# Moving the per-tile destination offsets and the spreading of the attention reciprocals from the Vector engine to the Scalar engine in the last phase

A Trainium2 kernel in raw Bass, reviewed for correctness before it was run.

## The reference

~~~python
import numpy as np
import jax
import jax.numpy as jnp
def _softmax(x, axis=-1):
    return jax.nn.softmax(x, axis=axis)
def _gelu(x):
    return jax.nn.gelu(x, approximate=True)
def _silu(x):
    return jax.nn.silu(x)
def _sigmoid(x):
    return jax.nn.sigmoid(x)
def _layernorm(x, axis=-1, eps=1e-05):
    m = jnp.mean(x, axis=axis, keepdims=True)
    v = jnp.var(x, axis=axis, keepdims=True)
    return (x - m) / jnp.sqrt(v + eps)
def _scatter_add(tgt, idx, src, axis=0):
    return tgt.at[idx].add(src)
def _segment_sum(src, seg, n):
    return jax.ops.segment_sum(src, seg, n)
kernel_name = 'mk_gps_d1_gnn_r8_9b27e5'
def setup_inputs(seed: int=0):
    np.random.seed(seed)
    _w = jnp.asarray
    def _rec_inputs():
        import jax
        import jax.numpy as jnp
        _gk = jax.random.key(seed)
        x = -0.0003713 + 1 * jax.random.normal(jax.random.fold_in(_gk, 1), (12500, 256), jnp.float32)
        src = jax.random.randint(jax.random.fold_in(_gk, 2), (200000,), 0, 12500, jnp.int32)
        dst = jax.random.randint(jax.random.fold_in(_gk, 3), (200000,), 0, 12500, jnp.int32)
        _o = jnp.argsort(dst, stable=True)
        src = src[_o]
        dst = dst[_o]
        edge_type_8 = jax.random.randint(jax.random.fold_in(_gk, 12), (200000,), 0, 8, jnp.int32)
        edge_weight = jax.random.uniform(jax.random.fold_in(_gk, 13), (200000,), jnp.float32, 0.0, 0.999999)
        return (x, src, dst, edge_type_8, edge_weight)
    x, src, dst, edge_type_8, edge_weight = _rec_inputs()
    def _L0_gnn_setup():
        import jax, jax.numpy as jnp
        import numpy as np
        N_NODES = 6250
        N_EDGES = 75000
        C_IN = 256
        C_OUT = 256
        N_REL = 8
        key = jax.random.key(seed)
        ks = jax.random.split(key, 7)
        x = jax.random.normal(ks[0], (N_NODES, C_IN), dtype=jnp.float32)
        edge_index = jax.random.randint(ks[1], (2, N_EDGES), 0, N_NODES, dtype=jnp.int64)
        edge_type = jax.random.randint(ks[2], (N_EDGES,), 0, N_REL, dtype=jnp.int64)
        edge_weight = jax.random.uniform(ks[3], (N_EDGES,), dtype=jnp.float32)
        weight = jax.random.normal(ks[4], (N_REL, C_IN, C_OUT), dtype=jnp.float32) * (1.0 / np.sqrt(C_IN))
        root = jax.random.normal(ks[5], (C_IN, C_OUT), dtype=jnp.float32) * (1.0 / np.sqrt(C_IN))
        bias = jnp.zeros((C_OUT,), dtype=jnp.float32)
        return {'x': x, 'edge_index': edge_index, 'edge_type': edge_type, 'edge_weight': edge_weight, 'weight': weight, 'root': root, 'bias': bias}
    _L0_gnn_all = _L0_gnn_setup()
    _L0_gnn_in = {k: v for k, v in _L0_gnn_all.items() if k in ('weight', 'root', 'bias')}
    del _L0_gnn_all
    def _L0_mix_setup():
        import jax, jax.numpy as jnp
        import numpy as np
        D_MODEL = 256
        NUM_HEADS = 8
        DEPTH = D_MODEL // NUM_HEADS
        B, L = (32, 512)
        def _feature_map(x):
            return jax.nn.elu(x) + 1.0
        key = jax.random.key(seed)
        ks = jax.random.split(key, 9)
        sc = 1.0 / np.sqrt(D_MODEL)
        return {'x': jax.random.normal(ks[0], (B, L, D_MODEL), dtype=jnp.float32), 'wq': jax.random.normal(ks[1], (D_MODEL, D_MODEL), dtype=jnp.float32) * sc, 'bq': jnp.zeros((D_MODEL,), dtype=jnp.float32), 'wk': jax.random.normal(ks[2], (D_MODEL, D_MODEL), dtype=jnp.float32) * sc, 'bk': jnp.zeros((D_MODEL,), dtype=jnp.float32), 'wv': jax.random.normal(ks[3], (D_MODEL, D_MODEL), dtype=jnp.float32) * sc, 'bv': jnp.zeros((D_MODEL,), dtype=jnp.float32), 'wo': jax.random.normal(ks[4], (D_MODEL, D_MODEL), dtype=jnp.float32) * sc, 'bo': jnp.zeros((D_MODEL,), dtype=jnp.float32)}
    _L0_mix_all = _L0_mix_setup()
    _L0_mix_in = {k: v for k, v in _L0_mix_all.items() if k in ('wq', 'bq', 'wk', 'bk', 'wv', 'bv', 'wo', 'bo')}
    del _L0_mix_all
    def _L0_ffn_setup():
        import jax, jax.numpy as jnp
        import numpy as np
        E, D, H, TOP_K = (6, 256, 256, 2)
        ROUTER_H = D // 2
        key = jax.random.key(seed)
        ks = jax.random.split(key, 12)
        s = 1.0 / np.sqrt(D)
        sh = 1.0 / np.sqrt(H)
        sr = 1.0 / np.sqrt(ROUTER_H)
        return {'features': jax.random.normal(ks[0], (8, 512, D), dtype=jnp.float32), 'router_w1': jax.random.uniform(ks[1], (D, ROUTER_H), jnp.float32, -s, s), 'router_b1': jnp.zeros((ROUTER_H,), jnp.float32), 'router_w2': jax.random.uniform(ks[2], (ROUTER_H, E), jnp.float32, -sr, sr), 'router_b2': jnp.zeros((E,), jnp.float32), 'expert_w1': jax.random.uniform(ks[3], (E, D, H), jnp.float32, -s, s), 'expert_b1': jnp.zeros((E, H), jnp.float32), 'expert_w2': jax.random.uniform(ks[4], (E, H, H), jnp.float32, -sh, sh), 'expert_b2': jnp.zeros((E, H), jnp.float32), 'expert_w3': jax.random.uniform(ks[5], (E, H, D), jnp.float32, -sh, sh), 'expert_b3': jnp.zeros((E, D), jnp.float32)}
    _L0_ffn_all = _L0_ffn_setup()
    _L0_ffn_in = {k: v for k, v in _L0_ffn_all.items() if k in ('router_w1', 'router_b1', 'router_w2', 'router_b2', 'expert_w1', 'expert_b1', 'expert_w2', 'expert_b2', 'expert_w3', 'expert_b3')}
    del _L0_ffn_all
    return {'x': x, 'src': src, 'dst': dst, 'edge_type_8': edge_type_8, 'edge_weight': edge_weight, 'L0_gnn_weight': _L0_gnn_in['weight'], 'L0_gnn_root': _L0_gnn_in['root'], 'L0_gnn_bias': _L0_gnn_in['bias'], 'L0_mix_wq': _L0_mix_in['wq'], 'L0_mix_bq': _L0_mix_in['bq'], 'L0_mix_wk': _L0_mix_in['wk'], 'L0_mix_bk': _L0_mix_in['bk'], 'L0_mix_wv': _L0_mix_in['wv'], 'L0_mix_bv': _L0_mix_in['bv'], 'L0_mix_wo': _L0_mix_in['wo'], 'L0_mix_bo': _L0_mix_in['bo'], 'L0_ffn_router_w1': _L0_ffn_in['router_w1'], 'L0_ffn_router_b1': _L0_ffn_in['router_b1'], 'L0_ffn_router_w2': _L0_ffn_in['router_w2'], 'L0_ffn_router_b2': _L0_ffn_in['router_b2'], 'L0_ffn_expert_w1': _L0_ffn_in['expert_w1'], 'L0_ffn_expert_b1': _L0_ffn_in['expert_b1'], 'L0_ffn_expert_w2': _L0_ffn_in['expert_w2'], 'L0_ffn_expert_b2': _L0_ffn_in['expert_b2'], 'L0_ffn_expert_w3': _L0_ffn_in['expert_w3'], 'L0_ffn_expert_b3': _L0_ffn_in['expert_b3']}
def reference(x, src, dst, edge_type_8, edge_weight, L0_gnn_weight, L0_gnn_root, L0_gnn_bias, L0_mix_wq, L0_mix_bq, L0_mix_wk, L0_mix_bk, L0_mix_wv, L0_mix_bv, L0_mix_wo, L0_mix_bo, L0_ffn_router_w1, L0_ffn_router_b1, L0_ffn_router_w2, L0_ffn_router_b2, L0_ffn_expert_w1, L0_ffn_expert_b1, L0_ffn_expert_w2, L0_ffn_expert_b2, L0_ffn_expert_w3, L0_ffn_expert_b3):
    import jax
    import jax.numpy as jnp
    def _L0_gnn_ref(x, edge_index, edge_type, edge_weight, weight, root, bias):
        import jax, jax.numpy as jnp
        import numpy as np
        N_NODES = 6250
        N_EDGES = 75000
        C_IN = 256
        C_OUT = 256
        N_REL = 8
        N, C = x.shape
        R = weight.shape[0]
        src, dst = (edge_index[0], edge_index[1])
        msg = x[src] * edge_weight[:, None]
        seg = edge_type * N + dst
        sums = jax.ops.segment_sum(msg, seg, num_segments=R * N)
        cnt = jax.ops.segment_sum(jnp.ones_like(edge_weight), seg, num_segments=R * N)
        h = sums / jnp.maximum(cnt, 1.0)[:, None]
        h = h.reshape(R, N, C)
        out = jnp.einsum('rnc,rco->no', h, weight)
        out = out + x @ root + bias
        return out
    def _L0_mix_ref(x, wq, bq, wk, bk, wv, bv, wo, bo):
        import jax, jax.numpy as jnp
        import numpy as np
        D_MODEL = 256
        NUM_HEADS = 8
        DEPTH = D_MODEL // NUM_HEADS
        B, L = (32, 512)
        def _feature_map(x):
            return jax.nn.elu(x) + 1.0
        b, l, _ = x.shape
        q = (x @ wq + bq).reshape(b, l, NUM_HEADS, DEPTH)
        k = (x @ wk + bk).reshape(b, l, NUM_HEADS, DEPTH)
        v = (x @ wv + bv).reshape(b, l, NUM_HEADS, DEPTH)
        q = _feature_map(q)
        k = _feature_map(k)
        kv = jnp.einsum('blhd,blhe->bhde', k, v)
        k_sum = jnp.sum(k, axis=1)
        qkv = jnp.einsum('blhd,bhde->blhe', q, kv)
        normalizer = jnp.einsum('blhd,bhd->blh', q, k_sum) + 1e-06
        out = qkv / normalizer[..., None]
        out = out.reshape(b, l, D_MODEL)
        return out @ wo + bo
    def _L0_ffn_ref(features, router_w1, router_b1, router_w2, router_b2, expert_w1, expert_b1, expert_w2, expert_b2, expert_w3, expert_b3):
        import jax, jax.numpy as jnp
        import numpy as np
        E, D, H, TOP_K = (6, 256, 256, 2)
        ROUTER_H = D // 2
        rh = jax.nn.relu(features @ router_w1 + router_b1)
        expert_logits = jax.nn.softmax(rh @ router_w2 + router_b2, axis=-1)
        top_w, top_i = jax.lax.top_k(expert_logits, TOP_K)
        routing_weights = jax.nn.softmax(top_w, axis=-1)
        h1 = jax.nn.relu(jnp.einsum('bsd,edh->bseh', features, expert_w1) + expert_b1)
        h2 = jax.nn.relu(jnp.einsum('bseh,ehf->bsef', h1, expert_w2) + expert_b2)
        expert_out = jnp.einsum('bsef,efo->bseo', h2, expert_w3) + expert_b3
        sel = jnp.take_along_axis(expert_out, top_i[:, :, :, None], axis=2)
        combined = jnp.sum(sel * routing_weights[..., None], axis=2)
        return combined
    edge_index = jnp.stack([src, dst])
    xn = _layernorm(x, axis=-1)
    x = x + _L0_gnn_ref(xn, edge_index, edge_type_8, edge_weight, L0_gnn_weight, L0_gnn_root, L0_gnn_bias) + _L0_mix_ref(xn[None], L0_mix_wq, L0_mix_bq, L0_mix_wk, L0_mix_bk, L0_mix_wv, L0_mix_bv, L0_mix_wo, L0_mix_bo)[0]
    x = x + _L0_ffn_ref(_layernorm(x, axis=-1)[None], L0_ffn_router_w1, L0_ffn_router_b1, L0_ffn_router_w2, L0_ffn_router_b2, L0_ffn_expert_w1, L0_ffn_expert_b1, L0_ffn_expert_w2, L0_ffn_expert_b2, L0_ffn_expert_w3, L0_ffn_expert_b3)[0]
    return x
_drawn_inputs = setup_inputs
def setup_inputs(seed=0):
    import zlib
    import numpy as np
    out = dict(_drawn_inputs(seed))
    spreads = {'L0_gnn_bias': (0.0, 0.1),
     'L0_mix_bq': (0.0, 0.8),
     'L0_mix_bk': (0.0, 0.8),
     'L0_mix_bv': (0.0, 0.1),
     'L0_mix_bo': (0.0, 0.1),
     'L0_ffn_router_b1': (0.0, 0.384),
     'L0_ffn_router_b2': (0.0, 0.1),
     'L0_ffn_expert_b1': (0.0, 0.8),
     'L0_ffn_expert_b2': (0.0, 0.524),
     'L0_ffn_expert_b3': (0.0, 0.1)}
    factors = {'L0_mix_wq': 8.0, 'L0_mix_wk': 8.0, 'L0_mix_wv': 6.899}
    for name, (base, spread) in spreads.items():
        noise = np.random.default_rng([zlib.crc32(name.encode()), seed]).standard_normal(out[name].shape)
        drawn = base * np.exp(spread * noise) if base else spread * noise
        out[name] = jnp.asarray(drawn.astype(out[name].dtype))
    for name, factor in factors.items():
        out[name] = (out[name] * factor).astype(out[name].dtype)
    return out
~~~

## The kernel before

This version passed the check below.

Parts that the change does not touch are left out, as marked.

~~~python
import concourse.bass as bass
from concourse import mybir
from concourse.alu_op_type import AluOpType as ALU
from contextlib import ExitStack
F32 = mybir.dt.float32
F32R = mybir.dt.float32r
I32 = mybir.dt.int32
ACT = mybir.ActivationFunctionType
AX = mybir.AxisListType
N, C, E, REL = 12500, 256, 200000, 8
HEADS, EXPERTS = 8, 6
P = 128
KC = C // P
NT = P
SUB = 4
NS = SUB * NT
SUPER = -(-N // NS)
TILES_N = -(-N // NT)
LAST_T = TILES_N - SUB * (SUPER - 1)
LAST_W = LAST_T * NT
LAST_ROWS = N - (TILES_N - 1) * NT
BT = 4
BE = BT * P
REAL_BLOCKS = -(-E // BE)
BLOCKS = 400
TILES = BLOCKS * BT
TROWS = SUB * SUPER
ROWS, LIN = 125, 1600
PART = LIN // 4
RANGE = 17
SIZES = (6, 6, 5)
PT = max(SIZES)
PARTS = SUB * len(SIZES)
SLOTS, BUFS = 6, 2
PAD = (RANGE + 1) * P
NOWHERE = 1.0e9
PLAIN = 4
GROWS, GH = 96, 32
AHEAD_W3 = {0: (3,), 1: (4,), 2: (5, 6), 3: (7, 8), 4: (9, 10), 5: (11,)}
SPLIT_AT = {0: (4,), 1: (5, 6), 2: (7, 8), 3: (9, 10), 4: (11,)}
KEYED = 9
KEY_BUFS = 3
WEIGHTS_AT = (2, 5, 9)
YB = 4
LN_EPS = 1e-5
DEN_EPS = 1e-6
def gps_layer(nc, x, src, dst, etype, ew, g_w, g_root, g_b, wq, bq, wk, bk, wv, bv, wo, bo,
              r_w1, r_b1, r_w2, r_b2, e_w1, e_b1, e_w2, e_b2, e_w3, e_b3, out):
    assert BLOCKS >= REAL_BLOCKS and E == ROWS * LIN and LAST_T == 2
    y_tab = nc.dram_tensor("y_tab", [N * REL, C], F32).ap()
    xt_tab = nc.dram_tensor("xt_tab", [SUPER, P, 2 * KC * NS], F32).ap()
    seg_tab = nc.dram_tensor("seg_tab", [E], F32).ap()
    etab = nc.dram_tensor("etab", [E + PAD, 3], F32).ap()
    x_tab = nc.dram_tensor("x_tab", [TILES_N * NT, C], F32).ap()
    dpad = nc.dram_tensor("dpad", [-(-E // P), P], I32).ap()
# ... lines 56 to 58 left out
    with whole:
        def sbuf(scope, name, shape, dt=F32):
            return scope.enter_context(nc.sbuf_tensor(name, shape, dt))
        def psum(scope, name, shape=(P, 512)):
            return scope.enter_context(nc.psum_tensor(name, list(shape), F32))
        def sem(name):
            return whole.enter_context(nc.semaphore(name))
# ... lines 66 to 83 left out
        with pa:
# ... lines 85 to 99 left out
            BC = 4
            LAST = BLOCKS - 3 * P
            FULL = E // BE - 3 * P
            REST = E - (E // BE) * BE
# ... lines 104 to 176 left out
            ETAB_AT, ETAB_ROWS = 80, 32
            M_BIAS, M_VMM, M_ROW, M_ENDS, M_WORST, M_FILL = 0, 1, 9, 10, 11, 12
            block = pa.enter_context(nc.Block())
            @block.sync
            def _(sp):
# ... lines 182 to 189 left out
                def store_x(s):
                    sp.wait_ge(xb_set, s + 1)
                    T = tiles_of(s)
# ... lines 193 to 254 left out
            def _(act):
# ... lines 256 to 272 left out
                def high(s):
# ... lines 274 to 276 left out
                    W = tiles_of(s) * NT
# ... lines 278 to 291 left out
                act.wait_ge(wkv_in, 32)
                act.activation(wkv_hi[:, :, :], wkv_raw[:, :, :], ACT.Copy).then_inc(wkv_hi_set, 1)
                for u in range(TILES_N):
                    s, t = u // SUB, u % SUB
# ... lines 296 to 299 left out
                    for b in range(YB):
# ... lines 301 to 305 left out
                        act.activation(yst[:, h, 2 * b:2 * b + 2, :],
                                       yb[(YB * u + b) % 3][:, :].rearrange("p (r n) -> p r n", r=2),
                                       ACT.Copy).then_inc(y_ev, 1)
                        if more and b == 1 and t == 0:
                            root_of_variance(s + 1)
# ... lines 311 to 313 left out
            def _(pool):
# ... lines 315 to 317 left out
                pool.affine_select(out=ident[:, :], in_=ident[:, :], compare_op=ALU.not_equal, fill=1.0,
                                   base=0, pattern=[[-1, P]], channel_multiplier=1).then_inc(ident_set, 1)
                pool.memset(rows_i[:, :, 3, :], -1).then_inc(pads_set, 1)
                pool.wait_ge(wr_in, 64)
# ... lines 322 to 325 left out
                for i, b in enumerate((g_b, bo)):
                    pool.dma_start(bgo_sb[:, i, :], b.rearrange("(a n) -> a n", a=1).to_broadcast([P, C])).then_inc(bgo_in, 16)
                for i, b in enumerate((bk, bv)):
                    pool.dma_start(bkv_sb[:, i * C:(i + 1) * C],
                                   b.rearrange("(a n) -> a n", a=1).to_broadcast([P, C])).then_inc(bkv_in, 16)
                pool.memset(ones[:, :], 1.0)
                pool.memset(one_c[:, :], 1.0)
# ... lines 333 to 339 left out
                pool.iota(bid[:, :], pattern=[[1, TILES]], base=0, channel_multiplier=0,
                          allow_small_or_imprecise_dtypes=True).then_inc(consts_set, 1)
                pool.memset(pad3[:, :, 0:1].bitcast(I32), 0)
                pool.memset(pad3[:, :, 2:3], 0.0).then_inc(pad3_set, 1)
# ... lines 344 to 354 left out
                with pool.If(disorder > 0):
                    uses = pool.alloc_register("brute_uses")
                    pool.reg_mov(uses, 1)
                    with pool.Fori(0, ROWS) as j:
# ... lines 359 to 361 left out
                        pool.dma_start(scan_f, seg_tab[bass.ds(j * LIN, LIN)].rearrange("(a n) -> a n", a=1)
                                       .to_broadcast([ROWS, LIN])).then_inc(brute_in, 16)
                pool.wait_ge(coef_set, 1)
                for i in range(4):
# ... lines 366 to 370 left out
            def _(dve):
# ... lines 372 to 390 left out
                def low(s):
                    W = tiles_of(s) * NT
                    for k in range(KC):
                        dve.wait_ge(hi_set, KC * s + k + 1)
                        dve.tensor_tensor(xhl[:, s % 2, 1, k, 0:W], tb[k][:, 0:W],
                                          xhl[:, s % 2, 0, k, 0:W].bitcast(F32), ALU.subtract).then_inc(lo_set, 1)
                def with_bias(s):
                    T = tiles_of(s)
                    dve.wait_ge(xn_ready, s + 1)
                    dve.tensor_tensor(xs[:, s % 2, 0:T, :], xs[:, s % 2, 0:T, :],
                                      out_bias[:, :].unsqueeze(1).to_broadcast([P, T, C]), ALU.add).then_inc(xb_set, 1)
                def relation(r):
                    two = (slice(None), slice(None), slice(2 * r, 2 * r + 2), slice(None))
                    dve.wait_ge(w_hi_set, r + 1)
                    dve.tensor_tensor(wr_lo[two], wr_raw[two], wr_hi[two].bitcast(F32), ALU.subtract).then_inc(w_split, 1)
                def turned(n, out_ap, in_ap):
                    dve.wait_ge(misc_full, n + 1)
# ... lines 408 to 448 left out
                def edges_of_nodes():
# ... lines 450 to 475 left out
                    dve.drain()
                    dve.tensor_scalar(lohi[:, 1:2], lohi[:, 1:2], -8388608.0, None, ALU.add).then_inc(row_ready, 1)
                def scan(r, part):
                    if part == 0:
# ... lines 480 to 553 left out
                def edges(u):
# ... lines 555 to 625 left out
                    if u == 30:
                        dve.wait_ge(misc_full, M_ROW + 1)
                        dve.tensor_copy(lo_row[:, :], misc[0:1, 0:TROWS])
                        dve.tensor_reduce(any_f[:, :], misc[0:1, P:P + TROWS], AX.X, ALU.max)
                        dve.tensor_copy(more_row[:, :], misc[0:1, P:P + TROWS]).then_inc(misc_free, 1)
                        dve.drain()
                        dve.tensor_copy(any_row[:, :], any_f[:, :])
# ... lines 633 to 760 left out
        with pc:
# ... lines 762 to 818 left out
            hot_r = sbuf(pc, "hot_r", [P, BUFS, PT, NT], F32R)
            with ExitStack() as px:
                xold = sbuf(px, "xold", [P, C])
                xhi = sbuf(px, "xhi", [P, C], F32R)
            row_hi = sbuf(pc, "row_hi", [P, BUFS, PT, C], F32R)
            tab = sbuf(pc, "tab", [P, 2, SUB, RANGE, 3])
            tab_i = tab[:, :, :, :, :].bitcast(I32)
            rel_w = sbuf(pc, "rel_w", [P, 2, SUB, RANGE])
            base_t = sbuf(pc, "base_t", [P, TILES_N])
            xtab = sbuf(pc, "xtab", [P, 3])
            xtab_i = xtab[:, :].bitcast(I32)
            xsel = sbuf(pc, "xsel", [P, NT], F32R)
            xrel = sbuf(pc, "xrel", [P, 1])
            with ExitStack() as ps:
                stage = [sbuf(ps, f"stage{i}", [P, EXPERTS, KC, C]) for i in range(2)]
            stage_q = xn[:, :, :].rearrange("p t c -> p (t c)").rearrange("p (a k n) -> p a k n", a=2, k=KC)
            h1_hi, h1_lo, h2_hi, h2_lo = (sbuf(pc, n, [P, KC, NS], F32R) for n in ("h1_hi", "h1_lo", "h2_hi", "h2_lo"))
            y = sbuf(pc, "y", [P, SUB, C])
            x1 = sbuf(pc, "x1", [P, SUB, C])
            acc = psum(pc, "acc", (P, SUB * C))
            NBANK = 5
# ... lines 840 to 865 left out
            M = len(loop_items)
            nth = {eng: sum(e == eng for _, _, e in loop_items) for eng in ("act", "dve")}
            mixed = {eng: sum(e == eng for _, _, e in first_items) for eng in ("act", "dve")}
            HIDDEN = 2 * EXPERTS * KC
# ... lines 870 to 874 left out
                return plan
            LOOP = layout(loop_items, 0, {"act": 0, "dve": 0})
            LAST_ONE = layout(last_items, 0, {"act": 0, "dve": 0})
            FIRST = layout(first_items, M - len(first_items), {e: nth[e] - mixed[e] for e in nth})
            order = [key for key in LOOP if key[0] in ("h1", "h2")]
            def nth_hidden(i, kind, e, m):
                return HIDDEN * i + order.index((kind, (e, m)))
            items_full = sem("items_full")
            emptied = {"act": sem("act_emptied"), "dve": sem("dve_emptied")}
            rden_ready, acc_full, x1_done = (sem(n) for n in ("rden_ready", "acc_full", "x1_done"))
            var_c, std_c, xn_c, d_ready, ex_ready, gap_ready, g2_ready, gate_ready = (
                sem(n) for n in ("var_c", "std_c", "xn_c", "d_ready", "ex_ready", "gap_ready", "g2_ready", "gate_ready"))
            y_ready, y_stored, xc_in, x1_in = (sem(n) for n in ("y_ready", "y_stored", "xc_in", "x1_in"))
            ft_hi_set, h_set, q_set = (sem(n) for n in ("ft_hi_set", "h_set", "q_set"))
            w_in = [sem(f"w{i}_in") for i in range(3)]
            b3_zero, b3_hi_set = (sem(n) for n in ("b3_zero", "b3_hi_set"))
            wqr_in, wqr_hi_set, wqr_split = (sem(n) for n in ("wqr_in", "wqr_hi_set", "wqr_split"))
            xk_in = [sem(f"xk_in{i}") for i in range(2)]
            key_proj, key_z, key_e, key_f, key_sum, kv_set = (
                sem(n) for n in ("key_proj", "key_z", "key_e", "key_f", "key_sum", "kv_set"))
            KEY_SUM, KEY_BANKS = 2, (3, 4, 0)
            w_hi_set, w_split_c, small_c = (sem(n) for n in ("ew_hi_set", "ew_split", "small_c"))
            sel_ready, hi_ready, lo_ready, portion_used = (
                sem(n) for n in ("sel_ready", "hi_ready", "lo_ready", "portion_used"))
            tab_in = [sem(f"tab_in{i}") for i in range(2)]
            rows_in = [sem(f"rows_in{g}") for g in range(SLOTS)]
            xtab_in, xold_in, xrows_in, xrows_split, xsum_done, xnew_set, xnew_out, base_set, x_tab_done, xsum_free = (
                sem(n) for n in ("xtab_in", "xold_in", "xrows_in", "xrows_split", "xsum_done", "xnew_set", "xnew_out",
                                 "base_set", "x_tab_done", "xsum_free"))
            def tiles(plan):
                return LAST_T if plan is LAST_ONE else SUB
            def full(i, plan, kind, arg):
                return (i + 1) * M + plan[kind, arg][1]
            def done(i, plan, kind, arg):
                _, _, eng, c = plan[kind, arg]
                return emptied[eng], (i + 1) * nth[eng] + c
            def parts(n):
                return PARTS if n < SUPER - 1 else LAST_T * len(SIZES)
            def portions_before(n, p):
                return PARTS * n + p + SLOTS
            def tables_free(eng, n, p):
                if PARTS * n + p >= BUFS:
                    eng.wait_ge(portion_used, portions_before(n, p) - BUFS + 1)
            def plain_before(n, p):
                return PLAIN * n + min(p, PLAIN)
# ... lines 920 to 939 left out
            def _(sp):
# ... lines 941 to 956 left out
                def load_table(n):
                    if n >= 2:
                        sp.wait_ge(portion_used, portions_before(n - 1, 0))
                    for t in range(SUB):
                        start = sp.value_load(lo_row[0:1, SUB * n + t:SUB * n + t + 1], min_val=0, max_val=E + P)
                        sp.dma_start(tab[:, n % 2, t, :, :].rearrange("p k c -> p (k c)"),
                                     etab[bass.ds(start, RANGE * P), :].rearrange("(p k) c -> p (k c)", k=RANGE)
                                     ).then_inc(tab_in[n % 2], 16)
                def load_xk(d):
                    if d >= 2:
# ... lines 967 to 987 left out
                sp.wait_ge(w_split_c, 3)
                sp.wait_ge(x_tab_done, 1)
                load_x1(0)
                for s in range(SUPER - 2):
# ... lines 992 to 1005 left out
                sp.wait_ge(y_stored, 16 * (SUPER + 2))
            @block.gpsimd
            def _(pool):
                xarrivals, xturns, xstores = (pool.alloc_register(f"leftover_{r}") for r in ("arrivals", "turns", "stores"))
                pool.reg_mov(xarrivals, 16)
                pool.reg_mov(xstores, 16)
                pool.reg_mov(xturns, 1)
                pool.iota(base_t[:, :], pattern=[[NT, TILES_N]], base=0, channel_multiplier=0,
                          allow_small_or_imprecise_dtypes=True).then_inc(base_set, 1)
                def count(register):
                    return pool.snap(register, min_val=1, max_val=1 << 24)
                def rows(out_ap, idx_ap, signal):
                    pool.indirect_dma_start(out=out_ap, out_offset=None, in_=y_tab[:, :],
                                            in_offset=bass.IndirectOffsetOnAxis(ap=idx_ap, axis=0)
                                            ).then_inc(signal, 16)
                def leftover(n, i):
                    start = pool.value_load(lo_row[0:1, bass.ds(n, 1)], min_val=0, max_val=E + P)
                    edge = pool.snap(start + RANGE * P + i * P).with_bounds(min_val=0, max_val=E + PAD - P)
                    row = pool.snap(n * P).with_bounds(min_val=0, max_val=(TILES_N - 1) * NT)
                    pool.dma_start(xtab[:, :], etab[bass.ds(edge, P), :]).then_inc(xtab_in, 16)
                    pool.dma_start(xold[:, :], x_tab[bass.ds(row, P), :]).then_inc(xold_in, 16)
                    arrived = count(xarrivals)
                    pool.wait_ge(xtab_in, arrived)
                    pool.reg_add(xarrivals, xarrivals, 16)
                    rows(xring[:, :], xtab_i[:, 0:1], xrows_in)
                    turn = count(xturns)
                    pool.wait_ge(xnew_set, turn)
                    pool.reg_add(xturns, xturns, 1)
                    pool.dma_start(x_tab[bass.ds(row, P), :], xold[:, :]).then_inc(xnew_out, 16)
                    stored = count(xstores)
                    pool.wait_ge(xnew_out, stored)
                    pool.reg_add(xstores, xstores, 16)
                def portion(n, p):
                    if p == 0:
                        pool.wait_ge(tab_in[n % 2], 16 * SUB * (n // 2 + 1))
                    pool.wait_ge(portion_used, portions_before(n, p) - SLOTS + 1)
                    for q, (t, k) in enumerate(tiles_of_portion(p)):
# ... lines 1043 to 1049 left out
            def _(act):
                def take(i, plan, kind, arg):
                    act.wait_ge(items_full, full(i, plan, kind, arg))
                    return bank[plan[kind, arg][0]]
                def gone(last):
                    last.then_inc(emptied["act"], 1)
                def queries(i, plan):
                    for m in range(KC):
                        b = take(i, plan, "q", m)
                        act.activation(eq[:, m, :], b[:, 0:NS], ACT.Exp, bias=bias_t[:, BQ + m:BQ + m + 1])
                        act.activation(b[:, 0:NS], b[:, 0:NS], ACT.Relu, bias=bias_t[:, BQ + m:BQ + m + 1]).then_inc(q_set, 1)
                def high(n, p):
                    if p >= parts(n):
                        return
                    act.wait_ge(tab_in[n % 2], 16 * SUB * (n // 2 + 1))
                    act.wait_ge(rows_in[p % SLOTS], 16 * gathers(n, p))
                    tables_free(act, n, p)
                    for q, (t, k) in enumerate(tiles_of_portion(p)):
                        last = act.activation(row_hi[:, p % BUFS, q, :], ring[:, p % SLOTS, q, :],
                                              ACT.Copy, scale=tab[:, n % 2, t, k, 2:3])
                    last.then_inc(hi_ready, 1)
                def iteration(i, plan):
                    T = tiles(plan)
                    W = T * NT
                    more = plan is LOOP
                    def hidden(kind, e, m):
# ... lines 1076 to 1078 left out
                        act.activation(dest[:, m, 0:W], b[:, 0:W], ACT.Relu, bias=bias)
                        act.activation(b[:, 0:W], b[:, 0:W], ACT.Relu, bias=bias).then_inc(h_set, 1)
                    act.wait_ge(var_c, i + 1)
                    act.activation(std[:, 0:T], mv[:, 0:T, 1], ACT.Sqrt, bias=eps_ln[:, :]).then_inc(std_c, 1)
                    if more:
                        queries(i, plan)
                    for k in range(KC):
                        act.wait_ge(items_full, full(i, plan, "ft", k))
                        act.activation(ft_hi[:, k, 0:W], bank[plan["ft", k][0]][:, 0:W], ACT.Copy).then_inc(ft_hi_set, 1)
                    b = take(i, plan, "rh", 0)
                    gone(act.activation(rh[:, 0:W], b[:, 0:W], ACT.Relu, bias=bias_t[:, RB1:RB1 + 1]))
# ... lines 1090 to 1093 left out
                    for e in range(EXPERTS):
                        for m in range(KC):
                            hidden("h2", e, m)
                        if e + 1 < EXPERTS:
                            for m in range(KC):
                                hidden("h1", e + 1, m)
                        if e == 0:
                            act.wait_ge(gap_ready, i + 1)
                            act.activation(rw[:, 1, 0:T], gap[:, 0:T], ACT.Exp).then_inc(g2_ready, 1)
                        if e == 1:
                            gone(act.activation(gate_t[:, 0:W], take(i, plan, "gt", 0)[0:GROWS, 0:W], ACT.Copy))
                        for p in SPLIT_AT.get(e, ()) if more else ():
                            high(i + 1, p)
                act.dma_start(wo_sb[:, :, :], wo.rearrange("(k p) n -> p k n", p=P)).then_inc(small_c, 16)
                act.dma_start(rb2_sb[:, :], r_b2.rearrange("(a n) -> a n", a=1).to_broadcast([P, EXPERTS])).then_inc(small_c, 16)
                act.dma_start(rw2_sb[:, :], r_w2).then_inc(small_c, 16)
                act.wait_ge(b3_zero, 1)
                for h in range(GROWS // GH):
                    act.dma_start(b3_raw[h * GH:h * GH + EXPERTS, :], e_b3).then_inc(small_c, 16)
                act.wait_ge(wqr_in, 32)
                act.activation(wqr_hi[:, :, :, :], stage_q, ACT.Copy).then_inc(wqr_hi_set, 1)
                act.wait_ge(small_c, 96)
                act.activation(b3_sb[:, :], b3_raw[:, :], ACT.Copy).then_inc(b3_hi_set, 1)
                def key_parts(v):
                    act.wait_ge(key_z, v + 1)
                    if v >= 2:
                        act.wait_ge(key_sum, v - 1)
                    z = zv[:, v % KEY_BUFS, 0:KC, 0:P]
                    act.activation(ek[:, v % KEY_BUFS, :].rearrange("p (k n) -> p k n", k=KC), z, ACT.Exp)
                    act.activation(kf[:, v % 2, :].rearrange("p (k n) -> p k n", k=KC), z, ACT.Relu).then_inc(key_e, 1)
                for p in range(PARTS):
                    if p < KEYED:
                        for j, v in enumerate(keys_of(p)):
                            key_parts(v)
                            if p > PLAIN and j == 2:
                                high(0, p - 1)
                    else:
                        if p == KEYED:
                            high(0, p - 1)
                        high(0, p)
                    if p == KEYED:
                        queries(-1, FIRST)
                        b = take(-1, FIRST, "kvt", 0)
                        gone(act.activation(kv_t[:, :, :], b[:, 0:KC * P].rearrange("p (k n) -> p k n", k=KC), ACT.Copy))
                    if p == KEYED + 1:
                        b = take(-1, FIRST, "kw", 0)
                        gone(act.activation(kw_sb[:, :, :], b[:, :].rearrange("p (k n) -> p k n", k=KC), ACT.Copy))
                    if p in WEIGHTS_AT:
                        j = WEIGHTS_AT.index(p)
                        act.wait_ge(w_in[j], 16 * (KC + (j == 0)))
                        if j == 0:
                            act.activation(rw1_hi[:, :, :], stage_r[:, :, :], ACT.Copy)
                        act.activation(w_hi[j][:, :, :, :], stage[j % 2][:, :, :, :], ACT.Copy).then_inc(w_hi_set, 1)
                for s in range(SUPER - 1):
                    iteration(s, LOOP)
                iteration(SUPER - 1, LAST_ONE)
            @block.vector
            def _(dve):
# ... lines 1152 to 1158 left out
                def leftover(n, i):
                    dve.wait_ge(xrows_in, dve.snap(xarrivals, min_val=16, max_val=1 << 24))
                    dve.tensor_tensor(xrel[:, :], xtab[:, 1:2], base_t[:, bass.ds(n, 1)], ALU.subtract)
                    dve.drain()
# ... lines 1163 to 1165 left out
                    dve.scalar_tensor_tensor(out=xlo[:, :], in0=xring[:, :], scalar=xtab[:, 2:3],
                                             in1=xhi[:, :].bitcast(F32), op0=ALU.mult, op1=ALU.subtract
                                             ).then_inc(xrows_split, 1)
                    dve.wait_ge(xold_in, dve.snap(xarrivals, min_val=16, max_val=1 << 24))
                    dve.reg_add(xarrivals, xarrivals, 16)
                    dve.wait_ge(xsum_done, dve.snap(xturns, min_val=1, max_val=1 << 24))
                    dve.reg_add(xturns, xturns, 1)
                    dve.tensor_tensor(xold[:, :], bank[0][:, 0:C], xold[:, :], ALU.add).then_inc(xnew_set, 1)
                    dve.drain()
                dve.wait_ge(base_set, 1)
                leftovers(dve, leftover)
                dve.sem_inc(xsum_free, 1)
# ... lines 1178 to 1191 left out
                    for k in range(KC):
                        dve.wait_ge(q_set, KC * (i + 1) + k + 1)
                        gone(dve.scalar_tensor_tensor(out=qf[:, k, :], in0=eq[:, k, :], scalar=1.0,
                                                      in1=bank[plan["q", k][0]][:, 0:NS], op0=ALU.min, op1=ALU.add))
                def denominators(i, plan):
                    b = take(i, plan, "den", 0)
                    gone(dve.tensor_scalar(rden[:, :, :].rearrange("p t h -> p (t h)"), b[:, 0:SUB * HEADS], DEN_EPS, None,
                                           ALU.add))
                    dve.drain()
                    dve.reciprocal(rden[:, :, :], rden[:, :, :])
                    dve.drain()
                    dve.tensor_copy(rden_c[:, :, :].rearrange("p t (h d) -> p (t h) d", h=HEADS),
                                    rden[:, :, :].rearrange("p t h -> p (t h)").unsqueeze(2)
                                    .to_broadcast([P, SUB * HEADS, C // HEADS])).then_inc(rden_ready, 1)
                def attention(i, plan):
                    for k in range(KC):
                        b = take(i, plan, "rd", k)
                        gone(dve.tensor_tensor(qf[:, k, :], qf[:, k, :], b[:, 0:NS], ALU.mult))
                def tables(n):
                    dve.wait_ge(tab_in[n % 2], 16 * SUB * (n // 2 + 1))
                    for t in range(SUB):
                        dve.tensor_scalar(rel_w[:, n % 2, t, :], tab[:, n % 2, t, :, 1], float(n * NS + t * NT), None,
                                          ALU.subtract)
                    dve.drain()
                def weighted(n, p):
                    if p >= parts(n):
                        return
                    tables_free(dve, n, p)
                    for q, (t, k) in enumerate(tiles_of_portion(p)):
                        last = dve.tensor_scalar(sel[:, p % BUFS, q, :], iota_w[:, :], rel_w[:, n % 2, t, k:k + 1],
                                                 tab[:, n % 2, t, k, 2:3], ALU.is_equal, ALU.mult)
                    last.then_inc(sel_ready, 1)
                def one_hot(n, p):
                    if p >= parts(n):
                        return
                    tables_free(dve, n, p)
                    (t, k), size = tiles_of_portion(p)[0], len(tiles_of_portion(p))
                    dve.tensor_tensor(hot_r[:, p % BUFS, 0:size, :], ramp[:, 0:NT].unsqueeze(1).to_broadcast([P, size, NT]),
                                      rel_w[:, n % 2, t, k:k + size].unsqueeze(2).to_broadcast([P, size, NT]), ALU.is_equal)
# ... lines 1231 to 1248 left out
                def logits(i, plan):
                    T = tiles(plan)
# ... lines 1251 to 1257 left out
                    dve.tensor_tensor(lg[:, 0:T, :], lg[:, 0:T, :], by_expert(lmax[:, 0:T], EXPERTS),
                                      ALU.subtract).then_inc(d_ready, 1)
                def best_two(i, plan):
                    T = tiles(plan)
# ... lines 1262 to 1283 left out
                def gates(i, plan):
                    T = tiles(plan)
# ... lines 1286 to 1300 left out
                    dve.tensor_tensor(gate3[:, 0:T, 2 * GH:2 * GH + 8], gate[:, 0:T, :], gate3[:, 0:T, 0:8].bitcast(F32),
                                      ALU.subtract).then_inc(gate_ready, 1)
                    dve.drain()
                def sums_and_statistics(i, T):
                    dve.wait_ge(x1_in, 32 * (i + 1) if i < SUPER - 1 else 32 * i + 16)
                    for h in range(T // 2):
                        dve.wait_ge(acc_full, 2 * i + h + 1)
                        dve.tensor_tensor(x1[:, 2 * h:2 * h + 2, :], acc[:, 2 * h * C:2 * (h + 1) * C].rearrange("p (t c) -> p t c", t=2),
                                          x1[:, 2 * h:2 * h + 2, :], ALU.add).then_inc(x1_done, 1)
                        dve.drain()
                        for t in (2 * h, 2 * h + 1):
# ... lines 1312 to 1324 left out
                def iteration(i, plan):
                    T = tiles(plan)
                    W = T * NT
# ... lines 1328 to 1349 left out
                    for e in range(EXPERTS):
# ... lines 1351 to 1382 left out
                        if e == 1:
                            dve.drain()
                            for h in range(T // 2):
                                b = take(i, plan, "b3", h)
                                gone(dve.tensor_tensor(y[:, 2 * h:2 * h + 2, :],
                                                       b[:, :].rearrange("p (t c) -> p t c", t=2),
                                                       y[:, 2 * h:2 * h + 2, :], ALU.add))
                        for p in coming[1:]:
                            low_rows(i + 1, p)
                        if more and e == EXPERTS - 3:
                            if i + 2 < SUPER:
                                tables(i + 2)
                        if e == EXPERTS - 1:
                            dve.drain()
                            dve.sem_inc(y_ready, 1)
                def key_value(v):
                    dve.wait_ge(key_proj, v + 1)
                    if v >= KEY_BUFS:
                        dve.wait_ge(key_sum, v - KEY_BUFS + 1)
                    dve.tensor_tensor(zv[:, v % KEY_BUFS, :, 0:P], bank[KEY_BANKS[v % KEY_BUFS]][:, :].rearrange("p (k n) -> p k n", k=2 * KC),
                                      bkv_sb[:, :].rearrange("p (k n) -> p k n", k=2 * KC), ALU.add).then_inc(key_z, 1)
# ... lines 1404 to 1407 left out
                def key_sums():
                    dve.wait_ge(key_sum, TILES_N)
                    kv_part = bank[KEY_SUM]
                    for k in range(KC):
                        dve.tensor_tensor(kv_bd[:, k, :], kv_part[:, k * (P + 1):k * (P + 1) + P], head_mask[:, :], ALU.mult)
                        last = dve.tensor_scalar(ksum_h[:, k, :], head_mask[:, ::C // HEADS],
                                                 kv_part[:, k * (P + 1) + P:(k + 1) * (P + 1)], None, ALU.mult)
                    last.then_inc(kv_set, 1)
                dve.memset(zv[:, :, :, :], 1.0)
                tables(0)
                for p in range(PARTS):
                    if p < KEYED:
                        for j, v in enumerate(keys_of(p)):
                            key_value(v)
                            if v:
                                key_features(v - 1)
                            if p and j == 0:
                                (weighted if p - 1 < PLAIN else one_hot)(0, p - 1)
                            if p > PLAIN and j == 4:
# ... lines 1427 to 1438 left out
                    if p == KEYED + 2:
                        attention(-1, FIRST)
                    if p in WEIGHTS_AT:
                        j = WEIGHTS_AT.index(p)
                        dve.wait_ge(w_hi_set, j + 1)
                        if j == 0:
                            dve.tensor_tensor(rw1_lo[:, :, :], stage_r[:, :, :], rw1_hi[:, :, :].bitcast(F32), ALU.subtract)
                        dve.tensor_tensor(w_lo[j][:, :, :, :], stage[j % 2][:, :, :, :], w_hi[j][:, :, :, :].bitcast(F32),
                                          ALU.subtract).then_inc(w_split_c, 1)
                tables(1)
                prepare(1, 0)
                prepare(1, 1)
                sums_and_statistics(0, SUB)
                for s in range(SUPER - 1):
                    iteration(s, LOOP)
                iteration(SUPER - 1, LAST_ONE)
            @block.tensor
            def _(pe):
                pe.sem_inc(items_full, M - len(first_items))
# ... lines 1458 to 1460 left out
                def leftover(n, i):
                    turn = pe.snap(xturns, min_val=1, max_val=1 << 24)
                    pe.wait_ge(xrows_split, turn)
                    pe.reg_add(xturns, xturns, 1)
                    pe.matmul(bank[0][:, 0:C], xsel[:, :], xhi[:, :], start=True, stop=False)
                    pe.matmul(bank[0][:, 0:C], xsel[:, :], xlo[:, :], start=False, stop=True).then_inc(xsum_done, 1)
                leftovers(pe, leftover)
                pe.wait_ge(xsum_free, 1)
                def give(i, plan, kind, arg):
                    b = plan[kind, arg][0]
# ... lines 1471 to 1476 left out
                def filled(last):
                    last.then_inc(items_full, 1)
                def in_parts(out_ap, hi, lo, src_hi, src_lo, more=False, begin=True):
                    parts = [(a(k), b(k)) for k in range(KC) for a, b in ((hi, src_hi), (hi, src_lo), (lo, src_hi))]
                    for i, (a, b) in enumerate(parts):
# ... lines 1482 to 1490 left out
                def root(i, plan):
                    for t in range(SUB):
                        if plan is LOOP and t % 2 == 0:
                            pe.wait_ge(x1_done, 2 * i + t // 2 + 1)
                        nodes = slice(t * NT, (t + 1) * NT)
                        last = in_parts(sums(t), lambda k: xc[:, 0, k, nodes], lambda k: xc[:, 1, k, nodes],
# ... lines 1497 to 1507 left out
                def spread(i, plan):
                    for k in range(KC):
                        b = give(i, plan, "rd", k)
                        pe.wait_ge(rden_ready, i + 2)
                        for t in range(SUB):
                            last = pe.transpose(b[:, t * NT:(t + 1) * NT],
# ... lines 1514 to 1538 left out
                def close_sum(i, plan):
                    pe.wait_ge(*done(i, plan, "rd", KC - 1))
                    for t in range(SUB):
# ... lines 1542 to 1544 left out
                        if t % 2 == 1:
                            last.then_inc(acc_full, 1)
                def iteration(i, plan):
                    more = plan is LOOP
                    T = tiles(plan)
                    W = T * NT
# ... lines 1551 to 1675 left out
_INS = ["x", "src", "dst", "edge_type_8", "edge_weight", "L0_gnn_weight", "L0_gnn_root", "L0_gnn_bias",
# ... lines 1677 to 1680 left out
def kernel(**inputs):
# ... lines 1682 to 1687 left out
    for name in _INS:
        a = _np.ascontiguousarray(inputs[name])
        arrays[f"in_{name}"] = a
        args.append(nc.dram_tensor(f"in_{name}", a.shape, _mybir.dt.from_np(a.dtype), kind="ExternalInput").ap())
    args.append(nc.dram_tensor("out_0", (12500, 256), _mybir.dt.float32, kind="ExternalOutput").ap())
# ... lines 1693 to 1696 left out
~~~

## The change

The Vector engine is the busy engine of the last phase, so two small jobs move to the Scalar engine. `tables(n)` now computes `rel_w` as an Identity activation whose bias is a negative tile offset from a new iota table `neg_t`. `by_feature(i)` copies each head's reciprocal across its features into `rden_c`. New semaphores `rel_set`, `rden_set` and `neg_set` carry the hand-overs, and `weighted` reads the existing `ramp` in place of `iota_w`.

~~~diff
--- before.py
+++ after.py
@@ -824,8 +824,9 @@
             tab = sbuf(pc, "tab", [P, 2, SUB, RANGE, 3])
             tab_i = tab[:, :, :, :, :].bitcast(I32)
             rel_w = sbuf(pc, "rel_w", [P, 2, SUB, RANGE])
             base_t = sbuf(pc, "base_t", [P, TILES_N])
+            neg_t = sbuf(pc, "neg_t", [P, TROWS])
             xtab = sbuf(pc, "xtab", [P, 3])
             xtab_i = xtab[:, :].bitcast(I32)
             xsel = sbuf(pc, "xsel", [P, NT], F32R)
             xrel = sbuf(pc, "xrel", [P, 1])
@@ -880,9 +881,9 @@
             def nth_hidden(i, kind, e, m):
                 return HIDDEN * i + order.index((kind, (e, m)))
             items_full = sem("items_full")
             emptied = {"act": sem("act_emptied"), "dve": sem("dve_emptied")}
-            rden_ready, acc_full, x1_done = (sem(n) for n in ("rden_ready", "acc_full", "x1_done"))
+            rden_set, rel_set, rden_ready, acc_full, x1_done = (sem(n) for n in ("rden_set", "rel_set", "rden_ready", "acc_full", "x1_done"))
             var_c, std_c, xn_c, d_ready, ex_ready, gap_ready, g2_ready, gate_ready = (
                 sem(n) for n in ("var_c", "std_c", "xn_c", "d_ready", "ex_ready", "gap_ready", "g2_ready", "gate_ready"))
             y_ready, y_stored, xc_in, x1_in = (sem(n) for n in ("y_ready", "y_stored", "xc_in", "x1_in"))
             ft_hi_set, h_set, q_set = (sem(n) for n in ("ft_hi_set", "h_set", "q_set"))
@@ -897,11 +898,11 @@
             sel_ready, hi_ready, lo_ready, portion_used = (
                 sem(n) for n in ("sel_ready", "hi_ready", "lo_ready", "portion_used"))
             tab_in = [sem(f"tab_in{i}") for i in range(2)]
             rows_in = [sem(f"rows_in{g}") for g in range(SLOTS)]
-            xtab_in, xold_in, xrows_in, xrows_split, xsum_done, xnew_set, xnew_out, base_set, x_tab_done, xsum_free = (
+            xtab_in, xold_in, xrows_in, xrows_split, xsum_done, xnew_set, xnew_out, base_set, neg_set, x_tab_done, xsum_free = (
                 sem(n) for n in ("xtab_in", "xold_in", "xrows_in", "xrows_split", "xsum_done", "xnew_set", "xnew_out",
-                                 "base_set", "x_tab_done", "xsum_free"))
+                                 "base_set", "neg_set", "x_tab_done", "xsum_free"))
             def tiles(plan):
                 return LAST_T if plan is LAST_ONE else SUB
             def full(i, plan, kind, arg):
                 return (i + 1) * M + plan[kind, arg][1]
@@ -1011,8 +1012,10 @@
                 pool.reg_mov(xstores, 16)
                 pool.reg_mov(xturns, 1)
                 pool.iota(base_t[:, :], pattern=[[NT, TILES_N]], base=0, channel_multiplier=0,
                           allow_small_or_imprecise_dtypes=True).then_inc(base_set, 1)
+                pool.iota(neg_t[:, :], pattern=[[-NT, TROWS]], base=0, channel_multiplier=0,
+                          allow_small_or_imprecise_dtypes=True).then_inc(neg_set, 1)
                 def count(register):
                     return pool.snap(register, min_val=1, max_val=1 << 24)
                 def rows(out_ap, idx_ap, signal):
                     pool.indirect_dma_start(out=out_ap, out_offset=None, in_=y_tab[:, :],
@@ -1057,8 +1060,19 @@
                     for m in range(KC):
                         b = take(i, plan, "q", m)
                         act.activation(eq[:, m, :], b[:, 0:NS], ACT.Exp, bias=bias_t[:, BQ + m:BQ + m + 1])
                         act.activation(b[:, 0:NS], b[:, 0:NS], ACT.Relu, bias=bias_t[:, BQ + m:BQ + m + 1]).then_inc(q_set, 1)
+                def by_feature(i):
+                    act.wait_ge(rden_set, i + 2)
+                    act.activation(rden_c[:, :, :].rearrange("p t (h d) -> p (t h) d", h=HEADS),
+                                   rden[:, :, :].rearrange("p t h -> p (t h)").unsqueeze(2)
+                                   .to_broadcast([P, SUB * HEADS, C // HEADS]), ACT.Copy).then_inc(rden_ready, 1)
+                def tables(n):
+                    act.wait_ge(tab_in[n % 2], 16 * SUB * (n // 2 + 1))
+                    for t in range(SUB):
+                        last = act.activation(rel_w[:, n % 2, t, :], tab[:, n % 2, t, :, 1], ACT.Identity,
+                                              bias=neg_t[:, SUB * n + t:SUB * n + t + 1])
+                    last.then_inc(rel_set, 1)
                 def high(n, p):
                     if p >= parts(n):
                         return
                     act.wait_ge(tab_in[n % 2], 16 * SUB * (n // 2 + 1))
@@ -1101,10 +1115,14 @@
                             act.wait_ge(gap_ready, i + 1)
                             act.activation(rw[:, 1, 0:T], gap[:, 0:T], ACT.Exp).then_inc(g2_ready, 1)
                         if e == 1:
                             gone(act.activation(gate_t[:, 0:W], take(i, plan, "gt", 0)[0:GROWS, 0:W], ACT.Copy))
+                        if more and e == 1:
+                            by_feature(i)
                         for p in SPLIT_AT.get(e, ()) if more else ():
                             high(i + 1, p)
+                        if more and e == EXPERTS - 3 and i + 2 < SUPER:
+                            tables(i + 2)
                 act.dma_start(wo_sb[:, :, :], wo.rearrange("(k p) n -> p k n", p=P)).then_inc(small_c, 16)
                 act.dma_start(rb2_sb[:, :], r_b2.rearrange("(a n) -> a n", a=1).to_broadcast([P, EXPERTS])).then_inc(small_c, 16)
                 act.dma_start(rw2_sb[:, :], r_w2).then_inc(small_c, 16)
                 act.wait_ge(b3_zero, 1)
@@ -1120,8 +1138,11 @@
                         act.wait_ge(key_sum, v - 1)
                     z = zv[:, v % KEY_BUFS, 0:KC, 0:P]
                     act.activation(ek[:, v % KEY_BUFS, :].rearrange("p (k n) -> p k n", k=KC), z, ACT.Exp)
                     act.activation(kf[:, v % 2, :].rearrange("p (k n) -> p k n", k=KC), z, ACT.Relu).then_inc(key_e, 1)
+                act.wait_ge(neg_set, 1)
+                tables(0)
+                tables(1)
                 for p in range(PARTS):
                     if p < KEYED:
                         for j, v in enumerate(keys_of(p)):
                             key_parts(v)
@@ -1137,8 +1158,9 @@
                         gone(act.activation(kv_t[:, :, :], b[:, 0:KC * P].rearrange("p (k n) -> p k n", k=KC), ACT.Copy))
                     if p == KEYED + 1:
                         b = take(-1, FIRST, "kw", 0)
                         gone(act.activation(kw_sb[:, :, :], b[:, :].rearrange("p (k n) -> p k n", k=KC), ACT.Copy))
+                        by_feature(-1)
                     if p in WEIGHTS_AT:
                         j = WEIGHTS_AT.index(p)
                         act.wait_ge(w_in[j], 16 * (KC + (j == 0)))
                         if j == 0:
@@ -1197,29 +1219,20 @@
                     b = take(i, plan, "den", 0)
                     gone(dve.tensor_scalar(rden[:, :, :].rearrange("p t h -> p (t h)"), b[:, 0:SUB * HEADS], DEN_EPS, None,
                                            ALU.add))
                     dve.drain()
-                    dve.reciprocal(rden[:, :, :], rden[:, :, :])
-                    dve.drain()
-                    dve.tensor_copy(rden_c[:, :, :].rearrange("p t (h d) -> p (t h) d", h=HEADS),
-                                    rden[:, :, :].rearrange("p t h -> p (t h)").unsqueeze(2)
-                                    .to_broadcast([P, SUB * HEADS, C // HEADS])).then_inc(rden_ready, 1)
+                    dve.reciprocal(rden[:, :, :], rden[:, :, :]).then_inc(rden_set, 1)
                 def attention(i, plan):
                     for k in range(KC):
                         b = take(i, plan, "rd", k)
                         gone(dve.tensor_tensor(qf[:, k, :], qf[:, k, :], b[:, 0:NS], ALU.mult))
-                def tables(n):
-                    dve.wait_ge(tab_in[n % 2], 16 * SUB * (n // 2 + 1))
-                    for t in range(SUB):
-                        dve.tensor_scalar(rel_w[:, n % 2, t, :], tab[:, n % 2, t, :, 1], float(n * NS + t * NT), None,
-                                          ALU.subtract)
-                    dve.drain()
                 def weighted(n, p):
                     if p >= parts(n):
                         return
+                    dve.wait_ge(rel_set, n + 1)
                     tables_free(dve, n, p)
                     for q, (t, k) in enumerate(tiles_of_portion(p)):
-                        last = dve.tensor_scalar(sel[:, p % BUFS, q, :], iota_w[:, :], rel_w[:, n % 2, t, k:k + 1],
+                        last = dve.tensor_scalar(sel[:, p % BUFS, q, :], ramp[:, 0:NT], rel_w[:, n % 2, t, k:k + 1],
                                                  tab[:, n % 2, t, k, 2:3], ALU.is_equal, ALU.mult)
                     last.then_inc(sel_ready, 1)
                 def one_hot(n, p):
                     if p >= parts(n):
@@ -1388,11 +1401,8 @@
                                                        b[:, :].rearrange("p (t c) -> p t c", t=2),
                                                        y[:, 2 * h:2 * h + 2, :], ALU.add))
                         for p in coming[1:]:
                             low_rows(i + 1, p)
-                        if more and e == EXPERTS - 3:
-                            if i + 2 < SUPER:
-                                tables(i + 2)
                         if e == EXPERTS - 1:
                             dve.drain()
                             dve.sem_inc(y_ready, 1)
                 def key_value(v):
@@ -1413,9 +1423,8 @@
                         last = dve.tensor_scalar(ksum_h[:, k, :], head_mask[:, ::C // HEADS],
                                                  kv_part[:, k * (P + 1) + P:(k + 1) * (P + 1)], None, ALU.mult)
                     last.then_inc(kv_set, 1)
                 dve.memset(zv[:, :, :, :], 1.0)
-                tables(0)
                 for p in range(PARTS):
                     if p < KEYED:
                         for j, v in enumerate(keys_of(p)):
                             key_value(v)
@@ -1444,9 +1453,8 @@
                         if j == 0:
                             dve.tensor_tensor(rw1_lo[:, :, :], stage_r[:, :, :], rw1_hi[:, :, :].bitcast(F32), ALU.subtract)
                         dve.tensor_tensor(w_lo[j][:, :, :, :], stage[j % 2][:, :, :, :], w_hi[j][:, :, :, :].bitcast(F32),
                                           ALU.subtract).then_inc(w_split_c, 1)
-                tables(1)
                 prepare(1, 0)
                 prepare(1, 1)
                 sums_and_statistics(0, SUB)
                 for s in range(SUPER - 1):
~~~

## The check

The check is the build for the chip, then a run in the instruction-level simulator with its race detector on. The run must end, and the outputs must be finite and agree with the reference within bounds. The ways it can end:

A. it passes
B. a data race: two accesses to the same memory (SBUF, PSUM or DRAM) that nothing orders, a PSUM bank conflict among them
C. a semaphore race: a wait that different increments can meet, or an increment or clear that is not ordered with a wait and can change what the wait sees
D. deadlock or hang: instructions wait on each other for ever, whether the build finds the cycle, the simulator stops, or the run times out
E. NaN or inf turns up in an output or on the way
F. wrong values: finite, but they differ from the reference by more than the check allows
G. a read of memory that was never written or still holds another tile's data, or an access out of bounds
H. the build refuses the kernel: no space, an operand or instruction that the hardware rules do not allow, or a check of the builder such as low-precision accumulation
I. the chip stops the program with an error

## The review, before the run

**`rel_w`, write to read.** ACT increments `rel_set` once per table, on the last of four activations. `high` already signals a group this way. `tables(0)` and `tables(1)` give 2, and `tables(i + 2)` in iteration i gives i+3. `dve.wait_ge(rel_set, n + 1)` matches for every n up to 24. `one_hot` has no wait, but the `weighted` calls for portions 0 to 3 of the same table precede it on DVE.

**`rel_w`, reuse.** `tables(i + 2)` overwrites the half that table i used. It first waits on `tab_in`. SP loads that table only after `portions_before(i + 1, 0)`, so PE has consumed every portion of table i and DVE has finished reading it. Safe.

**`tab` read by DVE.** DVE no longer waits on `tab_in`, yet `weighted` reads column 2. ACT waited on `tab_in` before raising `rel_set`, so the order carries over.

**`rden` and `rden_c`.** `reciprocal` carries `rden_set`; ACT waits for i+2, copies, and raises `rden_ready`; PE waits for i+2. Trips run from i=-1 to 23 on all sides, because `by_feature` is guarded by `more`. The next write of `rden` follows `attention(i-1)`, whose `rd` items PE filled only after `rden_ready`. The next `by_feature` write of `rden_c` follows `rden_set`, which DVE raises after that same `attention`. Both reuses are closed.

**Removed drains.** The Vector page of the Trainium skill says that a same-engine read after write is unsafe without a wait or similar separation.
- The drain at `e == EXPERTS - 3` was already skipped at i=23 and in the last iteration, so no later read there depends on it.
- `denominators` keeps the drain before `reciprocal`; DVE no longer reads the reciprocal itself.
- The drain inside `tables(0)` stood between `dve.memset(zv[:, :, :, :], 1.0)` and the first `key_value`. What remains is a write after a write on one in-order engine, with no read between them on DVE. PE and ACT read after a later DVE signal. A detector that demands completion between two writes would object.

**Blocking of ACT.** `tables(1)` now stands before all `key_parts`. If SP issued table 1 only after `load_xk` calls that need key progress, ACT would wait for ever. `load_table` itself has no wait for n < 2. Pool needs table 1 once 7 portions are used (12 + 6 - 6 + 1 = 13, less the 6 initial credits), so an early load is likely; the calls are not shown.

**`by_feature` in the loop.** It stands after h2(1), h1(2) and the gate copy, and before `high(i + 1, 5)`. It is likely safe if DVE calls `denominators` at e of at most 1 and PE's `spread` comes after h1(2) and after the item that the gate copy takes. At the start, `kw` must precede `rd` on PE; ACT's place for `kw` and DVE's `attention` at `KEYED + 2` suggest it does.

**`tables(i + 2)` in the loop.** Its table can load once iteration i starts. DVE waited for the same load at the same e before, so SP does not hold it until `y_ready` of that iteration.

**Shapes and values.** `neg_t` has 100 columns and the largest index is 4·24+3 = 99. Identity with scale 1 and an integer bias is exact for node numbers, and the `NOWHERE` filler stays far from 0 to 127. `ramp[:, 0:NT]` was already compared with `rel_w` in `one_hot`. ACT waits on `neg_set` before its first read.

**Space.** 400 bytes per partition are added. The overlays `px` and `ps` suggest tight SBUF, but the sum cannot be completed from the shown lines. Three more semaphores are unlikely to reach the limit.

The least trusted place is ACT's early `tables(1)` together with the position of `by_feature`. Next is the lost drain before `zv`.

A 66%, B 11%, C 1%, D 12%, E 1%, F 3%, G 1%, H 4%, I 1%

Forecast: A

## The result

The version failed with a data race.

~~~text
RaceCondition: Single-core race (core 0)
WRITE(zv) without proper synchronization with prior op WRITE(zv) which is DVE instruction #553, but this WRITE is only synchronized with DVE instructions through #552.
Prior Instruction I-17578 : DVE Memset out=[dt.float32@zv_set:[[1548, 128], [1, 1548]]] mode=Const constant=1065353216 
Current Instruction I-17580 : DVE TensorTensor wait:S[key_proj]>=1 out=[dt.float32@zv_set:[[1548, 128], [129, 4], [1, 128]]] in=[dt.float32@bank3_set:[[512, 128], [1, 512]], dt.float32@kw_sb_set:[[512, 128], [1, 512]]] op=AluOpType.add  update:S[key_z]++1
~~~

## The repair

A later version passed the same check. Against the failing version:

~~~diff
--- before.py
+++ after.py
@@ -1418,18 +1418,19 @@
                 def key_sums():
                     dve.wait_ge(key_sum, TILES_N)
                     kv_part = bank[KEY_SUM]
                     for k in range(KC):
                         dve.tensor_tensor(kv_bd[:, k, :], kv_part[:, k * (P + 1):k * (P + 1) + P], head_mask[:, :], ALU.mult)
                         last = dve.tensor_scalar(ksum_h[:, k, :], head_mask[:, ::C // HEADS],
                                                  kv_part[:, k * (P + 1) + P:(k + 1) * (P + 1)], None, ALU.mult)
                     last.then_inc(kv_set, 1)
                 dve.memset(zv[:, :, :, :], 1.0)
+                dve.drain()
                 for p in range(PARTS):
                     if p < KEYED:
                         for j, v in enumerate(keys_of(p)):
                             key_value(v)
                             if v:
                                 key_features(v - 1)
                             if p and j == 0:
                                 (weighted if p - 1 < PLAIN else one_hot)(0, p - 1)
                             if p > PLAIN and j == 4:
~~~

## Why

**The fault.** Before the change, the Vector engine's stream at this point was `dve.memset(zv[:, :, :, :], 1.0)`, then `tables(0)`, then the loop whose first trip calls `key_value(0)`. The body of `tables` ended in `dve.drain()`. That drain was written after the `rel_w` subtractions, but it also separated the memset from everything behind it.

The change moves `tables` to the Scalar engine and deletes both the Vector function and its calls. The drain goes with them. The memset is then followed by `key_value(0)` with no completion point between.

**How the message arises.** The memset writes all of `zv`: 3 buffers of 4 rows of 129 floats, or 1548 per partition, as in `[1548, 128], [1, 1548]`. `key_value(v)` writes `zv[:, v % KEY_BUFS, :, 0:P]`, printed as `[129, 4], [1, 128]`. Its wait is `S[key_proj]>=1`. Since the code waits for `v + 1`, this is v = 0, and `bank3` agrees with `KEY_BANKS[0]`.

The two writes share columns 0 to 127 of buffer 0. Column 128 keeps the ones.

Neither possible wait covers the memset:
- `dve.wait_ge(key_proj, v + 1)` waits for another engine's projection. No line shown makes that projection wait for the memset.
- The wait on `key_sum` applies only from `v >= KEY_BUFS`, which is 3.

The memset is DVE instruction #553 and the new write is known to follow DVE only through #552. The detector therefore lacks exactly one completion, the memset's. If the memset's store landed second, the projection would be replaced by 1.0.

**The repair.** The one added line, `dve.drain()` after the memset, restores the missing completion point. The PSUM page of the Trainium skill says that a drain waits for the engine to go fully idle, so the line establishes a real order and does not merely silence the check. It covers all three buffers, so the first writes for v = 1 and v = 2 are ordered as well.

**What has nothing to do with it.** The repair is that single line, and the rest of the change passed unaltered. Under this check, that clears `neg_t`, `rel_set`, `rden_set`, both `by_feature` calls, the early `tables(1)` on the Scalar engine and the use of `ramp` in `weighted`.

It also clears the other removed drains under this check: the one in `tables(1)` before `prepare(1, 0)`, the one in `tables(i + 2)`, and the one between `reciprocal` and the copy to `rden_c`. That last dependence now runs through `rden_set`.

**Not settled.** The run stopped at the first race, so whether v = 1 and v = 2 would also have been reported without the drain is not shown. What I-17579 is, and which line covers the engine through #552, cannot be read from the lines shown. Moving the memset ahead of an existing earlier drain might also serve; not run.

## On a chip

It is not shown that a chip would store the two writes in the wrong order: the Vector page measures stale reads after a write on the same engine, but gives no measurement for a write after a write. On that page the next instruction normally starts only once the pipe has emptied, but one that is not held starts earlier, so harm is not excluded. If the memset did land last, key and value projections in the buffer would silently become 1.0; this rests on the code.

## The review in hindsight

The review found the exact place and the exact reason, but chose another letter. It wrote that the drain inside `tables(0)` "stood between `dve.memset(zv[:, :, :, :], 1.0)` and the first `key_value`", and that "A detector that demands completion between two writes would object." It gave B 11% and forecast A.

The step that went wrong is the weight put on "What remains is a write after a write on one in-order engine, with no read between them on DVE." The sentence is true of the code, but the forecast treats issue order as enough for the check when both accesses are writes. Letter B speaks of two accesses that nothing orders and makes no exception for two writes or for one engine.

The overlap could be counted from the code: the memset covers all of `zv`, and `key_value(0)` writes part of it behind a wait on `key_proj`, another engine's signal. With no drain or DVE signal awaited between them, the suspicion was not closed by any line shown.

The doubt was also ranked badly. "The least trusted place is ACT's early `tables(1)`" put a deadlock reading first, while the lost drain came "Next". The later version kept `tables(1)` and `by_feature` where they were and passed. The review's checks of `rel_set`, `rden_set` and the reuse of `rel_w`, `rden` and `rden_c` held under this check.

## What to carry to other kernels

When a helper is deleted or moved to another engine, list every drain and wait inside it, and for each find all earlier accesses it completed, not only the helper's own. A drain at the end of a helper may be the only thing that orders an unrelated memset before it. Here the race detector treated two overlapping writes on the Vector engine as a race because no completion separated them, and a wait on another engine's signal does not help unless that signal depends on the completion of the first write.
